# Selective-scan step: one four-column scan per step, with PSUM banks moved from the matmul pool to the decay buffer

A Trainium2 kernel in raw Bass, reviewed for correctness before it was run.

## The reference

~~~python
import numpy as np
import jax
import jax.numpy as jnp
def _softmax(x, axis=-1):
    return jax.nn.softmax(x, axis=axis)
def _gelu(x):
    return jax.nn.gelu(x, approximate=True)
def _silu(x):
    return jax.nn.silu(x)
def _sigmoid(x):
    return jax.nn.sigmoid(x)
def _layernorm(x, axis=-1, eps=1e-05):
    m = jnp.mean(x, axis=axis, keepdims=True)
    v = jnp.var(x, axis=axis, keepdims=True)
    return (x - m) / jnp.sqrt(v + eps)
def _scatter_add(tgt, idx, src, axis=0):
    return tgt.at[idx].add(src)
def _segment_sum(src, seg, n):
    return jax.ops.segment_sum(src, seg, n)
kernel_name = 'mk_macaron_d1_jaxref_r2_1cf9a4'
def setup_inputs(seed: int=0):
    np.random.seed(seed)
    _w = jnp.asarray
    def _L0_attn_setup():
        import jax, jax.numpy as jnp
        import numpy as np
        B_, L_, D_ = (2, 512, 512)
        EXPAND, N_STATE, K_CONV = (2, 16, 4)
        D_INNER = D_ * EXPAND
        DT_RANK = (D_ + 15) // 16
        def _layernorm(x, w, b, eps=1e-05):
            mu = jnp.mean(x, axis=-1, keepdims=True)
            var = jnp.mean(jnp.square(x - mu), axis=-1, keepdims=True)
            return (x - mu) * jax.lax.rsqrt(var + eps) * w + b
        key = jax.random.key(seed)
        ks = jax.random.split(key, 10)
        sc = 0.02
        x = jax.random.normal(ks[0], (B_, L_, D_), jnp.float32)
        ln_w = jnp.ones((D_,), jnp.float32)
        ln_b = jnp.zeros((D_,), jnp.float32)
        W_in = jax.random.normal(ks[1], (2 * D_INNER, D_), jnp.float32) * sc
        W_conv = jax.random.normal(ks[2], (D_INNER, K_CONV), jnp.float32) * 0.2
        b_conv = jnp.zeros((D_INNER,), jnp.float32)
        W_xproj = jax.random.normal(ks[3], (DT_RANK + 2 * N_STATE, D_INNER), jnp.float32) * sc
        W_dt = jax.random.normal(ks[4], (D_INNER, DT_RANK), jnp.float32) * DT_RANK ** (-0.5)
        dt = jnp.exp(jax.random.uniform(ks[5], (D_INNER,), jnp.float32) * (np.log(0.1) - np.log(0.001)) + np.log(0.001))
        b_dt = dt + jnp.log(-jnp.expm1(-dt))
        A_log = jnp.log(jnp.broadcast_to(jnp.arange(1, N_STATE + 1, dtype=jnp.float32), (D_INNER, N_STATE)))
        D_skip = jnp.ones((D_INNER,), jnp.float32)
        W_out = jax.random.normal(ks[6], (D_, D_INNER), jnp.float32) * sc
        return {'x': x, 'ln_w': ln_w, 'ln_b': ln_b, 'W_in': W_in, 'W_conv': W_conv, 'b_conv': b_conv, 'W_xproj': W_xproj, 'W_dt': W_dt, 'b_dt': b_dt, 'A_log': A_log, 'D_skip': D_skip, 'W_out': W_out}
    _L0_attn_in = _L0_attn_setup()
    def _L0_ffn_setup():
        import jax, jax.numpy as jnp
        import numpy as np
        DIM = 512
        def _reference_tuple_inner(x, W_r, W_k, W_v, mu_r, mu_k):
            B, T, C = x.shape
            x_prev = jnp.concatenate([jnp.zeros((B, 1, C), x.dtype), x[:, :-1, :]], axis=1)
            xr = mu_r * x + (1.0 - mu_r) * x_prev
            xk = mu_k * x + (1.0 - mu_k) * x_prev
            r = jax.nn.sigmoid(jnp.einsum('btc,dc->btd', xr, W_r))
            k = jnp.einsum('btc,dc->btd', xk, W_k)
            k_act = jnp.square(jax.nn.relu(k))
            out = r * jnp.einsum('btc,dc->btd', k_act, W_v)
            new_state = x[:, -1, :]
            return (out, new_state)
        key = jax.random.key(seed)
        ks = jax.random.split(key, 6)
        B, T, C = (8, 1024, DIM)
        x = jax.random.normal(ks[0], (B, T, C), dtype=jnp.float32)
        s = 1.0 / np.sqrt(C)
        W_r = jax.random.uniform(ks[1], (C, C), jnp.float32, -s, s)
        W_k = jax.random.uniform(ks[2], (C, C), jnp.float32, -s, s)
        W_v = jax.random.uniform(ks[3], (C, C), jnp.float32, -s, s)
        mu_r = jax.random.uniform(ks[4], (C,), jnp.float32)
        mu_k = jax.random.uniform(ks[5], (C,), jnp.float32)
        return {'x': x, 'W_r': W_r, 'W_k': W_k, 'W_v': W_v, 'mu_r': mu_r, 'mu_k': mu_k}
    _L0_ffn_in = _L0_ffn_setup()
    _d = {'L0_attn_x': _L0_attn_in['x'], 'L0_attn_ln_w': _L0_attn_in['ln_w'], 'L0_attn_ln_b': _L0_attn_in['ln_b'], 'L0_attn_W_in': _L0_attn_in['W_in'], 'L0_attn_W_conv': _L0_attn_in['W_conv'], 'L0_attn_b_conv': _L0_attn_in['b_conv'], 'L0_attn_W_xproj': _L0_attn_in['W_xproj'], 'L0_attn_W_dt': _L0_attn_in['W_dt'], 'L0_attn_b_dt': _L0_attn_in['b_dt'], 'L0_attn_A_log': _L0_attn_in['A_log'], 'L0_attn_D_skip': _L0_attn_in['D_skip'], 'L0_attn_W_out': _L0_attn_in['W_out'], 'L0_ffn_W_r': _L0_ffn_in['W_r'], 'L0_ffn_W_k': _L0_ffn_in['W_k'], 'L0_ffn_W_v': _L0_ffn_in['W_v'], 'L0_ffn_mu_r': _L0_ffn_in['mu_r'], 'L0_ffn_mu_k': _L0_ffn_in['mu_k']}
    _x0 = _d['L0_attn_x']
    _d['L0_attn_x'] = jax.random.normal(jax.random.fold_in(jax.random.key(seed), 1), (4, 2048, 512), dtype=_x0.dtype)
    del _x0
    return _d
def reference(L0_attn_x, L0_attn_ln_w, L0_attn_ln_b, L0_attn_W_in, L0_attn_W_conv, L0_attn_b_conv, L0_attn_W_xproj, L0_attn_W_dt, L0_attn_b_dt, L0_attn_A_log, L0_attn_D_skip, L0_attn_W_out, L0_ffn_W_r, L0_ffn_W_k, L0_ffn_W_v, L0_ffn_mu_r, L0_ffn_mu_k):
    def _L0_attn_ref(x, ln_w, ln_b, W_in, W_conv, b_conv, W_xproj, W_dt, b_dt, A_log, D_skip, W_out):
        import jax, jax.numpy as jnp
        import numpy as np
        B_, L_, D_ = (2, 512, 512)
        EXPAND, N_STATE, K_CONV = (2, 16, 4)
        D_INNER = D_ * EXPAND
        DT_RANK = (D_ + 15) // 16
        def _layernorm(x, w, b, eps=1e-05):
            mu = jnp.mean(x, axis=-1, keepdims=True)
            var = jnp.mean(jnp.square(x - mu), axis=-1, keepdims=True)
            return (x - mu) * jax.lax.rsqrt(var + eps) * w + b
        B, L, D = x.shape
        residual = x
        xn = _layernorm(x, ln_w, ln_b)
        xz = jnp.einsum('bld,ed->ble', xn, W_in)
        xs, z = jnp.split(xz, 2, axis=-1)
        xp = jnp.pad(xs, ((0, 0), (K_CONV - 1, 0), (0, 0)))
        xc = b_conv + sum((xp[:, k:k + L, :] * W_conv[:, k] for k in range(K_CONV)))
        xc = jax.nn.silu(xc)
        dbl = jnp.einsum('ble,re->blr', xc, W_xproj)
        dt_low = dbl[..., :DT_RANK]
        B_ssm = dbl[..., DT_RANK:DT_RANK + N_STATE]
        C_ssm = dbl[..., DT_RANK + N_STATE:]
        delta = jax.nn.softplus(jnp.einsum('blr,er->ble', dt_low, W_dt) + b_dt)
        A = -jnp.exp(A_log)
        dA = jnp.exp(delta[..., None] * A)
        dBx = delta[..., None] * B_ssm[:, :, None, :] * xc[..., None]
        def step(h, inp):
            dA_t, dBx_t, C_t = inp
            h = dA_t * h + dBx_t
            y_t = jnp.einsum('bdn,bn->bd', h, C_t)
            return (h, y_t)
        h0 = jnp.zeros((B, D_INNER, N_STATE), x.dtype)
        _, ys = jax.lax.scan(step, h0, (dA.transpose(1, 0, 2, 3), dBx.transpose(1, 0, 2, 3), C_ssm.transpose(1, 0, 2)))
        y = ys.transpose(1, 0, 2) + D_skip * xc
        y = y * jax.nn.silu(z)
        out = jnp.einsum('ble,de->bld', y, W_out)
        return out + residual
    def _L0_ffn_ref(x, W_r, W_k, W_v, mu_r, mu_k):
        import jax, jax.numpy as jnp
        import numpy as np
        DIM = 512
        def _reference_tuple_inner(x, W_r, W_k, W_v, mu_r, mu_k):
            B, T, C = x.shape
            x_prev = jnp.concatenate([jnp.zeros((B, 1, C), x.dtype), x[:, :-1, :]], axis=1)
            xr = mu_r * x + (1.0 - mu_r) * x_prev
            xk = mu_k * x + (1.0 - mu_k) * x_prev
            r = jax.nn.sigmoid(jnp.einsum('btc,dc->btd', xr, W_r))
            k = jnp.einsum('btc,dc->btd', xk, W_k)
            k_act = jnp.square(jax.nn.relu(k))
            out = r * jnp.einsum('btc,dc->btd', k_act, W_v)
            new_state = x[:, -1, :]
            return (out, new_state)
        return _reference_tuple_inner(x, W_r, W_k, W_v, mu_r, mu_k)[0]
    x = L0_attn_x
    x = x + 0.5 * _L0_ffn_ref(_layernorm(x, axis=-1), L0_ffn_W_r, L0_ffn_W_k, L0_ffn_W_v, L0_ffn_mu_r, L0_ffn_mu_k)
    x = x + _L0_attn_ref(_layernorm(x, axis=-1), L0_attn_ln_w, L0_attn_ln_b, L0_attn_W_in, L0_attn_W_conv, L0_attn_b_conv, L0_attn_W_xproj, L0_attn_W_dt, L0_attn_b_dt, L0_attn_A_log, L0_attn_D_skip, L0_attn_W_out)
    x = x + 0.5 * _L0_ffn_ref(_layernorm(x, axis=-1), L0_ffn_W_r, L0_ffn_W_k, L0_ffn_W_v, L0_ffn_mu_r, L0_ffn_mu_k)
    return x
_drawn_inputs = setup_inputs
def setup_inputs(seed=0):
    import zlib
    import numpy as np
    out = dict(_drawn_inputs(seed))
    spreads = {'L0_attn_ln_w': (1.0, 0.2),
     'L0_attn_ln_b': (0.0, 0.1),
     'L0_attn_b_conv': (0.0, 0.1),
     'L0_attn_D_skip': (1.0, 0.2)}
    factors = {}
    for name, (base, spread) in spreads.items():
        noise = np.random.default_rng([zlib.crc32(name.encode()), seed]).standard_normal(out[name].shape)
        drawn = base * np.exp(spread * noise) if base else spread * noise
        out[name] = jnp.asarray(drawn.astype(out[name].dtype))
    for name, factor in factors.items():
        out[name] = (out[name] * factor).astype(out[name].dtype)
    return out
~~~

## The kernel before

This version passed the check below.

Parts that the change does not touch are left out, as marked.

~~~python
from contextlib import ExitStack
import concourse.bass as bass
from concourse import mybir
ALU = mybir.AluOpType
ACT = mybir.ActivationFunctionType
F32 = mybir.dt.float32
I32 = mybir.dt.int32
P = 128
T = 128
SEG = T + 1
EPS = 1e-5
RSQRT_GUESS = 1597463007.0
NEWTON = 3
class Marks:
    def __init__(self, sem, names):
        self.sem, self.names = sem, names.split() if isinstance(names, str) else names
        assert len(set(self.names)) == len(self.names)
    def at(self, chunk, name):
        return chunk * len(self.names) + (self.names.index(name) + 1)
def due(value):
    return not isinstance(value, int) or value > 0
def build(nc, x, mu_r, mu_k, w_r, w_k, w_v, ln_w, ln_b, w_in, w_conv, b_conv, w_x, w_dt, b_dt,
          a_log, d_skip, w_out, out):
    BATCHES, L, D = x.shape
    E, NS = a_log.shape
    R = w_dt.shape[0]
    KC = w_conv.shape[1]
    B = 2
    PAIRS = BATCHES // B
    NCH = L // T * PAIRS
    W = B * T
    CT, ET = D // P, E // P
    HT = ET // 2
    TB = W // P
    NSTEP = 2 * NS
    XR = R + 2 * NS
    NEXP, NSTT = NSTEP * HT, NSTEP * TB
    RING = 4
    SLOTS_BC = 4
    KEEP = 2
    DBANKS = 2
    SAVE = DBANKS // 2
    BANKS = 4
    assert TB == 2 and CT == 4 and HT == 4 and T == P and PAIRS == 2 and R == 32 and NS == 16 and XR == 64
    with ExitStack() as ctx:
        def sb(name, shape, dt=F32):
            return ctx.enter_context(nc.sbuf_tensor(name, shape, dt))
        def ps(name, shape):
            return ctx.enter_context(nc.psum_tensor(name, shape, F32))
        def sem(name):
            return ctx.enter_context(nc.semaphore(name))
        y_acc = ps("y_acc", [P, TB, 512])
        decay = ps("decay", [P, DBANKS, 2, B, T])
        mm = ps("mm", [P, BANKS, 512])
        wr_sb, wk_sb, wv_sb = (sb(n, [P, CT, D]) for n in ("wr_sb", "wk_sb", "wv_sb"))
        win_sb = sb("win_sb", [P, CT, 2 * E])
        wx_sb = sb("wx_sb", [P, ET, XR])
        wdt_sb = sb("wdt_sb", [P, E])
        wout_sb = sb("wout_sb", [P, ET, D])
        ident = sb("ident", [P, P])
        vec = sb("vec", [P, 6, CT])
        conv_sb = sb("conv_sb", [P, ET, KC])
        evec = sb("evec", [P, 4, ET])
        neg_a = sb("neg_a", [P, ET, NS])
        xscale = sb("xscale", [XR, 1])
        xin = sb("xin", [P, TB, D])
        res = sb("res", [P, PAIRS, TB, D])
        xout = sb("xout", [P, TB, D])
        ffn_row = [sb(f"ffn_row{i}", [P, TB, D]) for i in range(2)]
        ffn_col = [sb(f"ffn_col{i}", [P, CT, B * SEG]) for i in range(2)]
        ffn_mix = [sb(f"ffn_mix{i}", [P, CT, W]) for i in range(2)]
        ffn_last = [sb(f"ffn_last{i}", [P, PAIRS, CT, B]) for i in range(2)]
        stats = [sb(f"stats{i}", [P, TB, 6]) for i in range(3)]
        mv = [sb(f"mv{i}", [P, TB, 2]) for i in range(3)]
        nv = [sb(f"nv{i}", [P, 2 * TB]) for i in range(3)]
        shift = [sb(f"shift{i}", [P, TB]) for i in range(2)]
        nt = [sb(f"nt{i}", [P, 2 * TB]) for i in range(3)]
        rs = [sb(f"rs{i}", [P, 2 * TB]) for i in range(3)]
        xn_col = sb("xn_col", [P, PAIRS, CT, W])
        xs_pad = sb("xs_pad", [P, 2, 2, B, T + KC - 1])
        xs_last = sb("xs_last", [P, PAIRS, ET, B, KC - 1])
        xc2 = sb("xc2", [P, ET, W])
        gate = sb("gate", [P, ET, W])
        xdbl = sb("xdbl", [P, W])
        delta = sb("delta", [P, 2, HT, W])
        u = sb("u", [P, 2, HT, W])
        bc_all = sb("bc_all", [P, SLOTS_BC, 2, W])
        h = sb("h", [P, RING, HT, B, T])
        carry = sb("carry", [P, 2, NS, HT, B])
        state = sb("state", [P, PAIRS, NSTEP, HT, B])
        y_rows = sb("y_rows", [P, TB, 512])
        bc_dram = nc.dram_tensor("bc_scratch", (NCH, 2 * NS * W), F32).ap()
# ... lines 93 to 101 left out
        decay_done = sem("decay_done")
        dbx_done = sem("dbx_done")
        scan_done = sem("scan_done")
        saved = sem("saved")
        mult_done = sem("mult_done")
# ... lines 107 to 135 left out
        GROUPS = [("f0T0", 1, f_act[0], "xn0"), ("f0T1", 1, f_act[0], "xn1"),
# ... lines 137 to 152 left out
        SLOTS = -(-len(GROUPS) // BANKS) * BANKS
        NUMBER = {g[0]: n for n, g in enumerate(GROUPS)}
        def bank(group):
            return mm[:, NUMBER[group] % BANKS, :]
        def bank_free(it, group):
            n = NUMBER[group] - BANKS
            while True:
                if n < 0:
# ... lines 161 to 165 left out
                if it < -2:
                    return None
                n -= BANKS
        def soft(hf):
            return u[:, 0, :, :].rearrange("p e w -> p (e w)") if hf == 0 else \
# ... lines 171 to 189 left out
        def _(sp):
# ... lines 191 to 215 left out
            def load_bc(k, j):
                if j < SLOTS_BC:
                    if due(count := 16 * (k + 1)):
                        sp.wait_ge(bc_stored, count)
                        sp.sem_inc(passed_sp, 1)
                if due(count := 2 * NSTEP * k + 2 * (j - SLOTS_BC + 1)):
                    sp.wait_ge(dbx_done, count)
                    sp.sem_inc(passed_sp, 1)
                if due(count := NSTEP * k + (j - SLOTS_BC + 1)):
                    sp.wait_ge(mult_done, count)
                    sp.sem_inc(passed_sp, 1)
# ... lines 227 to 229 left out
            def body(it, pair):
# ... lines 231 to 240 left out
                if has(it, 0):
                    for j in range(22, NSTEP):
                        load_bc(it, j)
                if has(it, 1):
# ... lines 245 to 254 left out
        def _(pe):
# ... lines 256 to 324 left out
            def xproj(it, k, part):
# ... lines 326 to 329 left out
                if first(it):
                    pe.wait_ge(wx_loaded, 16)
                for et in range(HT * part, HT * part + HT):
                    last = pe.matmul(bank("xp")[0:XR, 0:W], wx_sb[:, et, :], xc2[:, et, :],
                                     start=et == 0, stop=et == ET - 1)
# ... lines 335 to 348 left out
            def sum_skip(k, hf):
                pe.wait_ge(h_act.sem, h_act.at(k, f"dd{hf}"))
                for tb in range(TB):
                    if due(count := y_act.at(k - 1 + hf, f"y{'ab'[tb]}{1 - hf}")):
                        pe.wait_ge(y_act.sem, count)
                    for e in range(HT):
                        last = pe.matmul(y_acc[:, tb, e * P:(e + 1) * P], ffn_mix[1][:, e, tb * P:(tb + 1) * P],
                                         ident[:, :], start=e == 0, stop=False, is_transpose=True,
# ... lines 357 to 370 left out
            def out_proj(it, k, tb, part):
# ... lines 372 to 377 left out
                gated, half = ((u[:, 1, :, :], 1), (ffn_col[1], 0))[part]
                for e in range(HT):
                    last = pe.matmul(bank(f"o{tb}"), gated[:, e, tb * P:(tb + 1) * P],
                                     wout_sb[:, HT * half + e, :], start=part == 0 and e == 0,
                                     stop=part == 1 and e == HT - 1)
                if part == 1 or tb == 1:
                    last.then_inc(y_pe.sem, 1)
            def sum_g(it, s):
                n = s % NS
                if due(count := NSTEP * it + s + 1):
                    pe.wait_ge(mult_done, count)
                for tb in range(TB):
                    for e in range(HT):
                        last = pe.matmul(y_acc[:, tb, e * P:(e + 1) * P], h[:, s % RING, e, tb, :],
                                         ident[:, :], start=False, stop=n == NS - 1, is_transpose=True,
                                         skip_group_check=True)
                last.then_inc(g_summed, 1)
            def body(it, pair):
                scan, front, back = has(it, 0), has(it, 1), has(it, -1)
                f, b = it + 1, it - 1
                for s in range(NSTEP):
                    if s == 0:
                        if back:
                            sum_g(b, NSTEP - 1)
                    elif scan and s % NS not in (1, 2):
                        sum_g(it, s - 1)
                    if front and s == 0:
                        ffn_turn(it, 0, f)
                    if scan and s == 0:
                        z(it, 0, pair)
                    if back and s == 5:
                        turn_y(it, b, 2)
                        turn_y(it, b, 3)
                    if front:
                        if s in (2, 3):
                            ffn_k(it, 0, f, s - 2)
                        if s in (4, 5):
                            ffn_r(it, 0, f, s - 4)
                    if scan and s in (7, 8):
                        dt_proj(it, it, 1, s - 7)
                    if front and s in (6, 7):
# ... lines 419 to 421 left out
                    if front and s == 13:
                        mamba_turn(it, f)
                    if scan and s == 13:
                        z(it, 1, pair)
                    if front and s in (14, 15):
# ... lines 427 to 429 left out
                    if front and s in (17, 19):
                        xs(it, f, (s - 13) // 2, 1 - pair)
                    if scan and s == 18:
                        z(it, 2, pair)
                    if back and s in (20, 21):
# ... lines 435 to 443 left out
                    if back:
                        if s == 26:
                            ffn_r(it, 1, b, 1)
                        if s in (27, 28):
                            ffn_v(it, 1, b, s - 27)
                    if scan and s == 30:
                        turn_y(it, it, 0)
                        turn_y(it, it, 1)
                        z(it, 3, pair)
                    if scan and s % NS == 2:
                        sum_skip(it, s // NS)
                        sum_g(it, s - 2)
# ... lines 456 to 458 left out
        def _(act):
# ... lines 460 to 585 left out
            def softplus_x(k, hf, j):
                if j == 0:
                    if due(count := NEXP * (k - 1) + NEXP // 2 * (hf + 1)):
                        act.wait_ge(decay_done, count)
                act.wait_ge(h_pe.sem, h_pe.at(k, f"dt{hf}_{j}"))
                for e in (2 * j, 2 * j + 1):
                    act.activation(delta[:, hf, e, :], bank(f"dt{hf}_{j}")[:, (e % 2) * W:(e % 2 + 1) * W],
                                   ACT.Identity,
                                   bias=evec[:, 1, HT * hf + e:HT * hf + e + 1]).then_inc(h_act.sem, 1)
            def softplus_exp(k, hf):
                if hf == 0:
                    if due(count := 2 * NSTEP * (k - 1) + NSTEP):
                        act.wait_ge(dbx_done, count)
                else:
                    if due(count := f_pool[1].at(k - 2, "o")):
# ... lines 601 to 603 left out
                act.wait_ge(h_act.sem, h_act.at(k, f"xd{hf}"))
                act.activation(soft(hf), delta[:, hf, :, :].rearrange("p e w -> p (e w)"),
                               ACT.Abs).then_inc(h_act.sem, 1)
                act.wait_ge(h_act.sem, h_act.at(k, f"abs{hf}"))
                act.activation(soft(hf), soft(hf), ACT.Exp, scale=-1.0).then_inc(h_act.sem, 1)
            def softplus_ln(k, hf):
                act.wait_ge(h_act.sem, h_act.at(k, f"exp{hf}"))
                act.activation(soft(hf), soft(hf), ACT.Ln, bias=1.0).then_inc(h_act.sem, 1)
            def skip_columns(k, hf, fronted=True):
                if hf == 0:
                    act.wait_ge(f_pe[0].sem, f_pe[0].at(k, "r1"))
                    if due(count := f_pe[1].at(k - 2, "k1")):
                        act.wait_ge(f_pe[1].sem, count)
                    if due(count := h_pe.at(k - 1, "sd1_1")):
                        act.wait_ge(h_pe.sem, count)
                else:
                    if fronted:
                        act.wait_ge(f_pe[0].sem, f_pe[0].at(k + 1, "r1"))
                    act.wait_ge(h_pe.sem, h_pe.at(k, "sd0_1"))
                for e in range(HT):
                    et = HT * hf + e
                    act.activation(ffn_mix[1][:, e, :], xc2[:, et, :], ACT.Copy,
                                   scale=evec[:, 3, et:et + 1]).then_inc(h_act.sem, 1)
            def keep_y(k, hf):
                if due(count := NSTEP * k + NS * (hf + 1)):
                    act.wait_ge(g_summed, count)
                if due(count := y_pe.at(k - 1 + hf, f"T{3 - 2 * hf}")):
                    act.wait_ge(y_pe.sem, count)
                for tb in range(TB):
                    act.activation(y_rows[:, tb, :], y_acc[:, tb, :], ACT.Copy).then_inc(y_act.sem, 1)
            def gate_tanh(k, j):
                act.wait_ge(z_pe.sem, z_pe.at(k, f"{j}"))
                if due(count := y_dve.at(k - 1, f"g{j}")):
                    act.wait_ge(y_dve.sem, count)
                act.activation(gate[:, 2 * j:2 * j + 2, :].rearrange("p c w -> p (c w)"), bank(f"z{j}"),
                               ACT.Tanh, scale=0.5).then_inc(z_act.sem, 1)
            def first_decay(k, hf):
                act.wait_ge(h_pool.sem, h_pool.at(k, f"xa{hf}"))
                c = carry[:, hf, :, :, :].rearrange("p n e b -> p (n e b)")
                act.activation(c, c, ACT.Exp).then_inc(h_act.sem, 1)
            def decays(it, s, j):
                hf, n = divmod(s, NS)
                q = 2 * s + j
                if j == 0:
                    act.wait_ge(h_dve.sem, h_dve.at(it, f"delta{hf}"))
                if due(count := 2 * NSTEP * it + q - DBANKS + 1):
                    act.wait_ge(scan_done, count)
                for e in (2 * j, 2 * j + 1):
                    act.activation(decay[:, q % DBANKS, e % 2, :, 1:T], col3(delta[:, hf, e, :])[:, :, 1:T], ACT.Exp,
                                   scale=neg_a[:, HT * hf + e, n:n + 1]).then_inc(decay_done, 1)
            def save(it, s, pair):
                if due(count := 2 * (NSTEP * it + s + 1)):
                    act.wait_ge(scan_done, count)
                act.activation(state[:, pair, s, :, :], h[:, s % RING, :, :, T - 1], ACT.Copy).then_inc(saved, 1)
            def body(it, pair):
                scan, front, back, ahead = has(it, 0), has(it, 1), has(it, -1), has(it, 2)
                f, b = it + 1, it - 1
                other = (pair + 1) % PAIRS
                for s in range(NSTEP):
                    if scan:
                        decays(it, s, 0)
                        decays(it, s, 1)
                    if s < SAVE:
                        if back:
                            save(b, NSTEP - SAVE + s, other)
                    elif scan:
                        save(it, s - SAVE, pair)
                    if back and s == 2:
                        gate_tanh(b, 3)
                    if back and s == KEEP:
                        keep_y(b, 1)
                    if scan and s == NS + KEEP:
                        keep_y(it, 0)
                    if front:
                        if s == 2:
                            ffn_columns(0, f, other)
                            ffn_before(0, f, 1)
                        if s == 4:
                            ffn_before(0, f, 0)
                    if scan and s == 4:
                        gate_tanh(it, 0)
                    if front:
                        if s in (4, 5):
                            ffn_relu2(0, f, s - 4)
                        if s in (9, 10):
                            ffn_tanh(0, f, s - 9)
                    if scan:
                        if s == 10:
                            softplus_x(it, 1, 0)
                        if s == 11:
                            softplus_x(it, 1, 1)
                            softplus_exp(it, 1)
                        if s == 11:
                            softplus_ln(it, 1)
                        if s == 13:
                            first_decay(it, 1)
                        if s == 13:
                            skip_columns(it, 1, front)
                    if front:
                        if s == 16:
                            mamba_columns(f, other)
                        if s == 17:
                            conv_start(f, 0, other)
                    if scan and s == 16:
                        gate_tanh(it, 1)
                    if back and s == 17:
                        ffn_norm(1, b, scan)
                    if front and s == 18:
                        conv_start(f, 1, other)
# ... lines 713 to 716 left out
                    if back and s == 19:
                        ffn_before(1, b, 1, scan, front)
                    if scan and s == 21:
                        gate_tanh(it, 2)
                    if front and s in (21, 22):
                        conv_start(f, s - 19, other)
                    if back and s == 21:
                        ffn_before(1, b, 0, scan, front)
                    if front and s in (22, 23):
                        conv_tanh(f, s - 20)
# ... lines 727 to 751 left out
        def _(dve):
            dve.memset(decay[:, :, :, :, :], 0.0).then_inc(init_dve, 1)
            dve.wait_ge(v_loaded, 16 * 9)
            dve.tensor_scalar(vec[:, 2:4, :], vec[:, 0:2, :], -1.0, 1.0, ALU.mult,
                              ALU.add).then_inc(init_dve, 1)
            dve.tensor_scalar(evec[:, 3, :], evec[:, 2, :], 0.5, None, ALU.mult).then_inc(init_dve, 1)
            dve.wait_ge(init_dve, 3)
            def norm_stats(q, marks, k, src):
# ... lines 760 to 765 left out
            def normalise(q, pool_marks, marks, k, src, dst, r0):
                dve.wait_ge(pool_marks.sem, pool_marks.at(k, f"y{NEWTON - 1}"))
                for tb in range(TB):
                    dve.tensor_scalar(dst[:, tb, :], src[:, tb, :], mv[q][:, tb, 0:1],
                                      rs[q][:, r0 + tb:r0 + tb + 1], ALU.subtract,
                                      ALU.mult).then_inc(marks.sem, 1)
            def ffn_stats(i, k, src):
                if due(count := f_pool[i].at(k - 1, "mean")):
                    dve.wait_ge(f_pool[i].sem, count)
                norm_stats(i, f_dve[i], k, src)
            def ffn_mix_in(i, k, q):
                for ct in range(CT):
                    dve.wait_ge(f_act[i].sem, f_act[i].at(k, f"{'pr' if q == 0 else 'pk'}{ct}"))
                    m = col3(mix(i, q)[:, ct, :])
                    dve.scalar_tensor_tensor(out=m, in0=fcol(i, ct, 1), scalar=vec[:, q, ct:ct + 1],
                                             in1=m, op0=ALU.mult, op1=ALU.add).then_inc(f_dve[i].sem, 1)
            def ffn_gate(i, k, tb):
                dve.wait_ge(f_pe[i].sem, f_pe[i].at(k, f"v{tb}"))
                dve.wait_ge(f_act[i].sem, f_act[i].at(k, f"th{tb}"))
                g = ffn_row[i][:, tb, :]
                dve.scalar_tensor_tensor(out=g, in0=g, scalar=1.0, in1=bank(f"f{i}v{tb}"), op0=ALU.add,
                                         op1=ALU.mult).then_inc(f_dve[i].sem, 1)
            def ffn_add(k, tb):
                dve.wait_ge(f_dve[0].sem, f_dve[0].at(k, f"g{tb}"))
                dve.tensor_tensor(xin[:, tb, :], ffn_row[0][:, tb, :], xin[:, tb, :],
                                  ALU.add).then_inc(f_dve[0].sem, 1)
            def mamba_inner(k):
                normalise(2, m_pool, m_dve, k, xin, ffn_row[0], TB)
# ... lines 794 to 797 left out
            def conv_taps(k, j):
                for q in range(KC - 1):
                    for c in range(2):
                        et = 2 * j + c
                        if q == 0:
                            dve.wait_ge(m_act.sem, m_act.at(k, f"tap{'ab'[c]}{j}"))
                        else:
                            dve.wait_ge(m_dve.sem, m_dve.at(k, f"c{q - 1}{'ab'[c]}{j}"))
                        o = col3(xc2[:, et, :])
                        dve.scalar_tensor_tensor(out=o, in0=xs_pad[:, j % 2, c, :, q:q + T],
                                                 scalar=conv_sb[:, et, q:q + 1], in1=o, op0=ALU.mult,
                                                 op1=ALU.add).then_inc(m_dve.sem, 1)
            def conv_silu(k, j):
                dve.wait_ge(m_act.sem, m_act.at(k, f"th{j}"))
                o = xc2[:, 2 * j:2 * j + 2, :].rearrange("p c w -> p (c w)")
                dve.scalar_tensor_tensor(out=o, in0=ffn_row[0][:, j % 2, :], scalar=1.0, in1=o, op0=ALU.add,
                                         op1=ALU.mult).then_inc(m_dve.sem, 1)
            def softplus_sum(k, hf):
                dve.wait_ge(h_act.sem, h_act.at(k, f"ln{hf}"))
                d = delta[:, hf, :, :].rearrange("p e w -> p (e w)")
                dve.scalar_tensor_tensor(out=d, in0=d, scalar=0.0,
                                         in1=soft(hf), op0=ALU.max,
                                         op1=ALU.add).then_inc(h_dve.sem, 1)
            def gate_silu(k, j):
                dve.wait_ge(z_act.sem, z_act.at(k, f"{j}"))
                g = gate[:, 2 * j:2 * j + 2, :].rearrange("p c w -> p (c w)")
                dve.scalar_tensor_tensor(out=g, in0=g, scalar=1.0, in1=bank(f"z{j}"), op0=ALU.add,
                                         op1=ALU.mult).then_inc(z_dve.sem, 1)
            def gate_y(k, j):
                dve.wait_ge(y_pe.sem, y_pe.at(k, f"T{j}"))
                dve.wait_ge(z_dve.sem, z_dve.at(k, f"{j}"))
                if j < 2:
                    if due(count := f_pe[1].at(k - 1, "v1")):
                        dve.wait_ge(f_pe[1].sem, count)
                    o = ffn_col[1][:, 2 * j:2 * j + 2, 0:W]
                else:
                    if due(count := 2 * NSTEP * (k + 1)):
                        dve.wait_ge(dbx_done, count)
                    o = u[:, 1, 2 * j - HT:2 * j - HT + 2, :]
                dve.tensor_tensor(o, gate[:, 2 * j:2 * j + 2, :],
                                  bank(f"YT{j}").rearrange("p (c w) -> p c w", c=2),
                                  ALU.mult).then_inc(y_dve.sem, 1)
            def out_add(k, tb, pair):
                dve.wait_ge(y_pe.sem, y_pe.at(k, f"o{tb}"))
                dve.wait_ge(m_pool.sem, m_pool.at(k, "res"))
                if due(count := 16 * TB * k):
                    dve.wait_ge(out_stored, count)
                dve.scalar_tensor_tensor(out=xout[:, tb, :], in0=bank(f"o{tb}"), scalar=0.5,
                                         in1=res[:, pair, tb, :], op0=ALU.mult,
                                         op1=ALU.add).then_inc(y_dve.sem, 1)
            def scan(it, s, j):
                q = 2 * s + j
                if j == 0:
                    if due(count := 2 * NSTEP * it + 2 * s + 2):
                        dve.wait_ge(dbx_done, count)
                if due(count := NEXP * it + 2 * (q + 1)):
                    dve.wait_ge(decay_done, count)
                hs = h[:, s % RING, 2 * j:2 * j + 2, :, :].rearrange("p e b t -> p (e b t)")
                dve.tensor_tensor_scan(hs, decay[:, q % DBANKS, :, :, :].rearrange("p e b t -> p (e b t)"),
                                       hs, 0.0, ALU.mult, ALU.add).then_inc(scan_done, 1)
            def weigh(it, s):
                if due(count := 2 * (NSTEP * it + s + 1)):
                    dve.wait_ge(scan_done, count)
                if due(count := NSTEP * it + s + 1):
                    dve.wait_ge(saved, count)
                dve.wait_ge(bc_loaded[s % SLOTS_BC], it * (16 * NSTEP // SLOTS_BC) + 16 * (s // SLOTS_BC + 1))
                hs = h[:, s % RING, :, :, :]
                cc = bc_all[:, s % SLOTS_BC, 1, :].rearrange("p (b t) -> p b t", b=B)
                dve.tensor_tensor(hs, hs, cc.unsqueeze(1).broadcast_to([P, HT, B, T]),
                                  ALU.mult).then_inc(mult_done, 1)
            def body(it, pair):
                scn, front, back, ahead = has(it, 0), has(it, 1), has(it, -1), has(it, 2)
                f, b = it + 1, it - 1
                other = (pair + 1) % PAIRS
                for s in range(NSTEP):
                    if scn:
                        scan(it, s, 0)
                        scan(it, s, 1)
                    if s == 0:
                        if back:
                            weigh(b, NSTEP - 1)
                    elif scn:
                        weigh(it, s - 1)
                    if back and s == 0:
                        gate_y(b, 0)
                        gate_y(b, 1)
                    if back and s == 1:
                        gate_silu(b, 3)
                    if front:
                        if s == 2:
                            ffn_mix_in(0, f, 1)
                        if s == 3:
                            ffn_mix_in(0, f, 0)
                    if scn and s == 3:
                        gate_silu(it, 0)
                    if scn and s == 15:
                        gate_silu(it, 1)
                    if back and s == 6:
                        gate_y(b, 2)
                        gate_y(b, 3)
                    if front:
                        if s == 9:
                            ffn_gate(0, f, 0)
                        if s == 10:
                            ffn_gate(0, f, 1)
                            ffn_add(f, 0)
                            ffn_add(f, 1)
                            dve.wait_ge(f_dve[0].sem, f_dve[0].at(f, "o1"))
                            if due(count := m_pool.at(f - 1, "v2")):
                                dve.wait_ge(m_pool.sem, count)
                            norm_stats(2, m_dve, f, xin)
                    if back and s == 11:
                        out_add(b, 0, other)
                    if scn and s == 11:
                        softplus_sum(it, 1)
                    if front and s == 12:
                        mamba_inner(f)
                    if back and s == 13:
                        out_add(b, 1, other)
                    if front and s == 13:
                        mamba_outer(f, other)
                    if back and s == 14:
                        dve.wait_ge(y_dve.sem, y_dve.at(b, "x1"))
# ... lines 921 to 946 left out
        def _(pool):
# ... lines 948 to 965 left out
            def rsqrt(q, marks, k, n):
                v, t, y = nv[q][:, 0:n], nt[q][:, 0:n], rs[q][:, 0:n]
                pool.wait_ge(marks.sem, marks.at(k, marks.names[marks.names.index("guess") - 1]))
                pool.sem_inc(passed_pool, 1)
                pool.tensor_scalar(y.bitcast(I32), v.bitcast(I32), -0.5, RSQRT_GUESS, ALU.mult,
                                   ALU.add).then_inc(marks.sem, 1)
                before = "guess"
                for i in range(NEWTON):
                    pool.wait_ge(marks.sem, marks.at(k, before))
                    pool.tensor_tensor(t, y, y, ALU.mult).then_inc(marks.sem, 1)
                    pool.wait_ge(marks.sem, marks.at(k, f"yy{i}"))
                    pool.tensor_tensor(t, t, v, ALU.mult).then_inc(marks.sem, 1)
                    pool.wait_ge(marks.sem, marks.at(k, f"vyy{i}"))
                    pool.sem_inc(passed_pool, 1)
                    pool.tensor_scalar(t, t, -0.5, 1.5, ALU.mult, ALU.add).then_inc(marks.sem, 1)
                    pool.wait_ge(marks.sem, marks.at(k, f"half{i}"))
                    pool.tensor_tensor(y, y, t, ALU.mult).then_inc(marks.sem, 1)
                    before = f"y{i}"
            def ffn_rstd(i, k):
# ... lines 985 to 987 left out
                pool.sem_inc(passed_pool, 1)
                pool.tensor_scalar(nv[i][:, 0:TB], mv[i][:, :, 1], 1.0, EPS, ALU.mult,
                                   ALU.add).then_inc(f_pool[i].sem, 1)
                rsqrt(i, f_pool[i], k, TB)
                pool.wait_ge(f_pool[i].sem, f_pool[i].at(k, f"y{NEWTON - 1}"))
                pool.tensor_tensor(shift[i][:, :], mv[i][:, :, 0], rs[i][:, 0:TB],
                                   ALU.mult).then_inc(f_pool[i].sem, 1)
                pool.wait_ge(f_pool[i].sem, f_pool[i].at(k, "mean"))
                pool.sem_inc(passed_pool, 1)
                pool.tensor_scalar(shift[i][:, :], shift[i][:, :], -1.0, 0.0, ALU.mult,
                                   ALU.add).then_inc(f_pool[i].sem, 1)
            def ffn_add(k):
                pool.wait_ge(f_dve[1].sem, f_dve[1].at(k, "g1"))
                pool.tensor_tensor(xout[:, :, :], xout[:, :, :], ffn_row[1][:, :, :],
                                   ALU.add).then_inc(f_pool[1].sem, 1)
            def mamba_rstd(k):
                if due(count := m_dve.at(k - 1, "ln1")):
                    pool.wait_ge(m_dve.sem, count)
                pool.wait_ge(m_dve.sem, m_dve.at(k, "mv1"))
                pool.sem_inc(passed_pool, 1)
                pool.tensor_scalar(nv[2][:, 0:TB], mv[2][:, :, 1], 1.0, EPS, ALU.mult,
                                   ALU.add).then_inc(m_pool.sem, 1)
                pool.tensor_scalar(nv[2][:, TB:2 * TB], mv[2][:, :, 1], 1.0 + EPS, EPS * EPS, ALU.mult,
                                   ALU.add).then_inc(m_pool.sem, 1)
                rsqrt(2, m_pool, k, 2 * TB)
            def make_res(k, pair):
                pool.wait_ge(m_dve.sem, m_dve.at(k, "ln1"))
                pool.tensor_tensor(res[:, pair, :, :], res[:, pair, :, :], xin[:, :, :], ALU.add).then_inc(m_pool.sem, 1)
            def first_delta(k, hf):
                pool.wait_ge(h_dve.sem, h_dve.at(k, f"delta{hf}"))
                d0 = delta[:, hf, :, :].rearrange("p e (b t) -> p e b t", b=B)[:, :, :, 0]
                pool.tensor_tensor(carry[:, hf, :, :, :],
                                   neg_a[:, HT * hf:HT * (hf + 1), :].rearrange("p e n -> p n e")
                                   .unsqueeze(3).broadcast_to([P, NS, HT, B]),
                                   d0.unsqueeze(1).broadcast_to([P, NS, HT, B]),
                                   ALU.mult).then_inc(h_pool.sem, 1)
            def first_state(k, hf, pair):
                pool.wait_ge(h_act.sem, h_act.at(k, f"a0{hf}"))
                if due(count := NSTEP * (k - 2) + NS * (hf + 1)):
                    pool.wait_ge(saved, count)
                pool.tensor_tensor(carry[:, hf, :, :, :], carry[:, hf, :, :, :],
                                   state[:, pair, NS * hf:NS * (hf + 1), :, :],
                                   ALU.mult).then_inc(h_pool.sem, 1)
            def make_u(k, hf):
                pool.wait_ge(m_dve.sem, m_dve.at(k, "silu3"))
                if hf == 1:
                    if due(count := y_pe.at(k - 1, "half1")):
                        pool.wait_ge(y_pe.sem, count)
                pool.tensor_tensor(u[:, hf, :, :], delta[:, hf, :, :], xc2[:, HT * hf:HT * (hf + 1), :],
                                   ALU.mult).then_inc(h_pool.sem, 1)
            def products(it, s, pair):
                hf, n = divmod(s, NS)
                if due(count := NSTEP * it + s - RING + 1):
                    pool.wait_ge(g_summed, count)
                    pool.sem_inc(passed_pool, 1)
                pool.wait_ge(bc_loaded[s % SLOTS_BC], it * (16 * NSTEP // SLOTS_BC) + 16 * (s // SLOTS_BC + 1))
                if n == 0:
                    pool.wait_ge(h_pool.sem, h_pool.at(it, f"carry{hf}"))
                bb = bc_all[:, s % SLOTS_BC, 0, :].rearrange("p (b t) -> p b t", b=B)
                pool.tensor_tensor(h[:, s % RING, :, :, :],
                                   u[:, hf, :, :].rearrange("p e (b t) -> p e b t", b=B),
                                   bb.unsqueeze(1).broadcast_to([P, HT, B, T]),
                                   ALU.mult).then_inc(dbx_done, 1)
                pool.wait_ge(dbx_done, 2 * NSTEP * it + 2 * s + 1)
                first = h[:, s % RING, :, :, 0]
                pool.tensor_tensor(first, first, carry[:, hf, n, :, :], ALU.add).then_inc(dbx_done, 1)
            def body(it, pair):
                scn, front, back, ahead = has(it, 0), has(it, 1), has(it, -1), has(it, 2)
                f, b = it + 1, it - 1
                for s in range(NSTEP):
                    if scn:
                        products(it, s, pair)
# ... lines 1060 to 1080 left out
def kernel(L0_attn_x, L0_attn_ln_w, L0_attn_ln_b, L0_attn_W_in, L0_attn_W_conv, L0_attn_b_conv,
# ... lines 1082 to 1099 left out
    args = [nc.dram_tensor(n, a.shape, mybir.dt.from_np(a.dtype), kind="ExternalInput").ap()
            for n, a in arrays.items()]
    out = nc.dram_tensor("out_0", tuple(L0_attn_x.shape), F32, kind="ExternalOutput").ap()
# ... lines 1103 to 1106 left out
~~~

## The change

The two half-width `tensor_tensor_scan` calls of each step become one call over all four channel tiles, which halves the number of scan instructions on VectorE. The decay factors get four PSUM banks, so a step's pair of banks is contiguous and ScalarE can prepare the next step while VectorE scans the current one. The matmul pool gives up two banks to pay for this. `scan_done` now counts one per step, and the lags of `save` and `keep_y` follow the deeper decay buffer.

~~~diff
--- before.py
+++ after.py
@@ -36,12 +36,12 @@
     XR = R + 2 * NS
     NEXP, NSTT = NSTEP * HT, NSTEP * TB
     RING = 4
     SLOTS_BC = 4
-    KEEP = 2
-    DBANKS = 2
+    KEEP = 3
+    DBANKS = 4
     SAVE = DBANKS // 2
-    BANKS = 4
+    BANKS = 2
     assert TB == 2 and CT == 4 and HT == 4 and T == P and PAIRS == 2 and R == 32 and NS == 16 and XR == 64
     with ExitStack() as ctx:
         def sb(name, shape, dt=F32):
             return ctx.enter_context(nc.sbuf_tensor(name, shape, dt))
@@ -645,15 +645,15 @@
                 hf, n = divmod(s, NS)
                 q = 2 * s + j
                 if j == 0:
                     act.wait_ge(h_dve.sem, h_dve.at(it, f"delta{hf}"))
-                if due(count := 2 * NSTEP * it + q - DBANKS + 1):
+                if due(count := NSTEP * it + s - 1):
                     act.wait_ge(scan_done, count)
                 for e in (2 * j, 2 * j + 1):
                     act.activation(decay[:, q % DBANKS, e % 2, :, 1:T], col3(delta[:, hf, e, :])[:, :, 1:T], ACT.Exp,
                                    scale=neg_a[:, HT * hf + e, n:n + 1]).then_inc(decay_done, 1)
             def save(it, s, pair):
-                if due(count := 2 * (NSTEP * it + s + 1)):
+                if due(count := NSTEP * it + s + 1):
                     act.wait_ge(scan_done, count)
                 act.activation(state[:, pair, s, :, :], h[:, s % RING, :, :, T - 1], ACT.Copy).then_inc(saved, 1)
             def body(it, pair):
                 scan, front, back, ahead = has(it, 0), has(it, 1), has(it, -1), has(it, 2)
@@ -844,20 +844,18 @@
                     dve.wait_ge(out_stored, count)
                 dve.scalar_tensor_tensor(out=xout[:, tb, :], in0=bank(f"o{tb}"), scalar=0.5,
                                          in1=res[:, pair, tb, :], op0=ALU.mult,
                                          op1=ALU.add).then_inc(y_dve.sem, 1)
-            def scan(it, s, j):
-                q = 2 * s + j
-                if j == 0:
-                    if due(count := 2 * NSTEP * it + 2 * s + 2):
-                        dve.wait_ge(dbx_done, count)
-                if due(count := NEXP * it + 2 * (q + 1)):
+            def scan(it, s):
+                if due(count := 2 * NSTEP * it + 2 * s + 2):
+                    dve.wait_ge(dbx_done, count)
+                if due(count := NEXP * it + HT * (s + 1)):
                     dve.wait_ge(decay_done, count)
-                hs = h[:, s % RING, 2 * j:2 * j + 2, :, :].rearrange("p e b t -> p (e b t)")
-                dve.tensor_tensor_scan(hs, decay[:, q % DBANKS, :, :, :].rearrange("p e b t -> p (e b t)"),
-                                       hs, 0.0, ALU.mult, ALU.add).then_inc(scan_done, 1)
+                hs = h[:, s % RING, :, :, :].rearrange("p e b t -> p (e b t)")
+                a = decay[:, 2 * (s % 2):2 * (s % 2) + 2, :, :, :].rearrange("p d e b t -> p (d e b t)")
+                dve.tensor_tensor_scan(hs, a, hs, 0.0, ALU.mult, ALU.add).then_inc(scan_done, 1)
             def weigh(it, s):
-                if due(count := 2 * (NSTEP * it + s + 1)):
+                if due(count := NSTEP * it + s + 1):
                     dve.wait_ge(scan_done, count)
                 if due(count := NSTEP * it + s + 1):
                     dve.wait_ge(saved, count)
                 dve.wait_ge(bc_loaded[s % SLOTS_BC], it * (16 * NSTEP // SLOTS_BC) + 16 * (s // SLOTS_BC + 1))
@@ -870,10 +868,9 @@
                 f, b = it + 1, it - 1
                 other = (pair + 1) % PAIRS
                 for s in range(NSTEP):
                     if scn:
-                        scan(it, s, 0)
-                        scan(it, s, 1)
+                        scan(it, s)
                     if s == 0:
                         if back:
                             weigh(b, NSTEP - 1)
                     elif scn:
~~~

## The check

The check is the build for the chip, then a run in the instruction-level simulator with its race detector on. The run must end, and the outputs must be finite and agree with the reference within bounds. The ways it can end:

A. it passes
B. a data race: two accesses to the same memory (SBUF, PSUM or DRAM) that nothing orders, a PSUM bank conflict among them
C. a semaphore race: a wait that different increments can meet, or an increment or clear that is not ordered with a wait and can change what the wait sees
D. deadlock or hang: instructions wait on each other for ever, whether the build finds the cycle, the simulator stops, or the run times out
E. NaN or inf turns up in an output or on the way
F. wrong values: finite, but they differ from the reference by more than the check allows
G. a read of memory that was never written or still holds another tile's data, or an access out of bounds
H. the build refuses the kernel: no space, an operand or instruction that the hardware rules do not allow, or a check of the builder such as low-precision accumulation
I. the chip stops the program with an error

## The review, before the run

**PSUM budget and shapes.** `y_acc` takes 2 banks, `decay` 4 and `mm` 2, which makes 8. One `DBANKS` entry is 2·2·128 fp32, exactly one bank. `decay[:, 2*(s%2):2*(s%2)+2]` flattens to 1024 contiguous elements in order (j, e%2, b, t), which matches `h`'s (e, b, t). The scan has one PSUM input and one SBUF input, and the Trainium skill's "Advanced Engine Details and Errata" allows one instruction to read several banks. Column t=0 of every segment stays 0 from the memset, so the longer scan restarts at each segment. Safe.

**`scan_done`.** There is one increment per step.
- `decays(s)` reuses the banks of step s-2 and waits for `NSTEP*it + s - 1`, which means scans through s-2. Correct.
- `save` and `weigh` wait for `NSTEP*it + s + 1`. Correct.
- `scan` waits for `HT*(s+1)` decays and `2s+2` products. Correct.

**Buffers under the looser ACT/DVE coupling.**
- `h`: a product waits for `g_summed`, which follows `weigh`, which follows `saved`. Safe.
- `carry[1]`: its rewrite follows `decays(k,10)`, hence every scan of chunk k-1. Safe.
- `carry[0]`: the `dbx_done` wait in `softplus_exp` covers it.
- `state`: `save` follows the scan, which follows the products that need `first_state`. Safe.
- `y_acc`: `sum_skip` waits for both `keep_y` marks. PE step 2 now waits on ACT step 3, which needs only scan 1 and `sum_g(b,31)`. No cycle there.

**Engine lag.** DVE step s runs `weigh(s-1)`, which needs `save(s-1)`, now at ACT step s+1. An ACT extra in step s may therefore no longer depend on a DVE extra of step s or later. The visible pairs respect this, for example `first_decay` at 13 on `softplus_sum` at 11.

**Matmul pool with `BANKS = 2`: least trusted.** `bank_free` makes a group wait for the reader of the group that last held its bank, as a rule the one two places earlier in `GROUPS`. The schedule of steps did not change. Consider a middle chunk with `front`, `scan` and `back` all true:
- PE step 4 writes `f0r0`. From the call sites, its reader is `ffn_tanh(0, f, 0)` at ACT step 9 (`if s in (9, 10)`).
- PE step 5 runs `turn_y(it, b, 2)` and `turn_y(it, b, 3)`, both before `ffn_r(..., 1)`.
- If `GROUPS` follows PE order, the sequence is r0, YT2, YT3, r1. YT3 lands in r0's bank and must wait for ACT step 9.
- DVE step 6 runs `gate_y(b, 3)`, which waits for `y_pe` mark `T3`, the result of that transpose. DVE has then finished scans 0..6 only.
- ACT step 8 passes, since it needs scan 6. ACT step 9 starts with `decays(it, 9, 0)`, which waits for `NSTEP*it + 8`, meaning scan 7. Scan 7 is queued on DVE behind `gate_y(b, 3)`.

The cycle is: YT3 waits for tanh r0 at ACT 9, which waits for scan 7, which waits for DVE step 6, which waits for YT3. With four banks, YT3 reused a bank whose reader runs several steps earlier, so the old version had no such cycle.

Listing r0, r1, YT2, YT3 closes the same loop through YT2. Only an interleaved listing such as r0, YT2, r1, YT3 would put YT3 behind YT2 and escape. The table is not shown, so this is the remaining doubt.

Other places survive two banks under PE order:
- `f0T0` after z3, freed by `gate_silu(b,3)` at DVE 1.
- k1 after z0, freed at DVE 3.
- z1 after the mamba transpose, freed at ACT 16.
- xs3 after xs2, freed at ACT 21. `RING = 4` covers the PE lag.

**Numerics.** The arithmetic per element is unchanged.

Chances: A 24%, B 5%, C 1%, D 64%, E 1%, F 2%, G 1%, H 2%, I 0%.

Forecast: D

## The result

The version deadlocked.

~~~text
DeadlockException: Deadlock detected!
simulate(): machine quiescent with 19 timeline(s) still parked — deadlock:
  core 0 I-12789: parked on SemWait { wait: SyncWait { sync_type: semaphore, id: 126, ant_name: Some("g_summed"), wait_mode: sem_ge_imm, wait_value: Some(38), wait_reg: None }, receive_overhead_ns: 8 }
  core 0 I-2386: parked on DeviceAcquire { device: Engine { engine: PE, component: WAIT_STAGE }, role: OTHER, parts: DeviceParts { mask: 65535, mode: 0 } }
  core 0 I-2386: parked on SemWait { wait: SyncWait { sync_type: semaphore, id: 129, ant_name: Some("ffn0_act"), wait_mode: sem_ge_imm, wait_value: Some(59), wait_reg: None }, receive_overhead_ns: 29 }
  core 0 I-2387: parked on DeviceAcquire { device: Engine { engine: PE, component: WAIT_STAGE }, role: OTHER, parts: DeviceParts { mask: 65535, mode: 0 } }
  core 0 I-2388: parked on DeviceAcquire { device: Engine { engine: PE, component: WAIT_STAGE }, role: OTHER, parts: DeviceParts { mask: 65535, mode: 0 } }
  core 0 I-2389: parked on DeviceAcquire { device: Engine { engine: PE, component: WAIT_STAGE }, role: OTHER, parts: DeviceParts { mask: 65535, mode: 0 } }
  core 0 I-2392: parked on DeviceAcquire { device: Engine { engine: PE, component: WAIT_STAGE }, role: OTHER, parts: DeviceParts { mask: 65535, mode: 0 } }
  core 0 I-302: parked on SemWait { wait: SyncWait { sync_type: semaphore, id: 125, ant_name: Some("mult_done"), wait_mode: sem_ge_imm, wait_value: Some(39), wait_reg: None }, receive_overhead_ns: 0 }
  core 0 I-6226: parked on SemWait { wait: SyncWait { sync_type: semaphore, id: 123, ant_name: Some("scan_done"), wait_mode: sem_ge_imm, wait_value: Some(40), wait_reg: None }, receive_overhead_ns: 8 }
  core 0 I-6227: parked on DeviceAcquire { device: Engine { engine: Activation, component: WAIT_STAGE }, role: OTHER, parts: DeviceParts { mask: 65535, mode: 0 } }
  core 0 I-6229: parked on DeviceAcquire { device: Engine { engine: Activation, component: WAIT_STAGE }, role: OTHER, parts: DeviceParts { mask: 65535, mode: 0 } }
  core 0 I-6230: parked on DeviceAcquire { device: Engine { engine: Activation, component: WAIT_STAGE }, role: OTHER, parts: DeviceParts { mask: 65535, mode: 0 } }
  core 0 I-6232: parked on DeviceAcquire { device: Engine { engine: Activation, component: WAIT_STAGE }, role: OTHER, parts: DeviceParts { mask: 65535, mode: 0 } }
  core 0 I-6234: parked on DeviceAcquire { device: Engine { engine: Activation, component: WAIT_STAGE }, role: OTHER, parts: DeviceParts { mask: 65535, mode: 0 } }
[cut]
~~~

## The repair

A later version passed the same check. Against the failing version:

~~~diff
--- before.py
+++ after.py
@@ -31,22 +31,22 @@
     W = B * T
     CT, ET = D // P, E // P
     HT = ET // 2
     TB = W // P
     NSTEP = 2 * NS
     XR = R + 2 * NS
     NEXP, NSTT = NSTEP * HT, NSTEP * TB
     RING = 4
     SLOTS_BC = 4
-    KEEP = 3
-    DBANKS = 4
+    KEEP = 2
+    DBANKS = 2
     SAVE = DBANKS // 2
-    BANKS = 2
+    BANKS = 4
     assert TB == 2 and CT == 4 and HT == 4 and T == P and PAIRS == 2 and R == 32 and NS == 16 and XR == 64
     with ExitStack() as ctx:
         def sb(name, shape, dt=F32):
             return ctx.enter_context(nc.sbuf_tensor(name, shape, dt))
         def ps(name, shape):
             return ctx.enter_context(nc.psum_tensor(name, shape, F32))
         def sem(name):
             return ctx.enter_context(nc.semaphore(name))
         y_acc = ps("y_acc", [P, TB, 512])
@@ -640,25 +640,25 @@
             def first_decay(k, hf):
                 act.wait_ge(h_pool.sem, h_pool.at(k, f"xa{hf}"))
                 c = carry[:, hf, :, :, :].rearrange("p n e b -> p (n e b)")
                 act.activation(c, c, ACT.Exp).then_inc(h_act.sem, 1)
             def decays(it, s, j):
                 hf, n = divmod(s, NS)
                 q = 2 * s + j
                 if j == 0:
                     act.wait_ge(h_dve.sem, h_dve.at(it, f"delta{hf}"))
-                if due(count := NSTEP * it + s - 1):
+                if due(count := 2 * NSTEP * it + q - DBANKS + 1):
                     act.wait_ge(scan_done, count)
                 for e in (2 * j, 2 * j + 1):
                     act.activation(decay[:, q % DBANKS, e % 2, :, 1:T], col3(delta[:, hf, e, :])[:, :, 1:T], ACT.Exp,
                                    scale=neg_a[:, HT * hf + e, n:n + 1]).then_inc(decay_done, 1)
             def save(it, s, pair):
-                if due(count := NSTEP * it + s + 1):
+                if due(count := 2 * (NSTEP * it + s + 1)):
                     act.wait_ge(scan_done, count)
                 act.activation(state[:, pair, s, :, :], h[:, s % RING, :, :, T - 1], ACT.Copy).then_inc(saved, 1)
             def body(it, pair):
                 scan, front, back, ahead = has(it, 0), has(it, 1), has(it, -1), has(it, 2)
                 f, b = it + 1, it - 1
                 other = (pair + 1) % PAIRS
                 for s in range(NSTEP):
                     if scan:
                         decays(it, s, 0)
@@ -679,20 +679,20 @@
                             ffn_columns(0, f, other)
                             ffn_before(0, f, 1)
                         if s == 4:
                             ffn_before(0, f, 0)
                     if scan and s == 4:
                         gate_tanh(it, 0)
                     if front:
                         if s in (4, 5):
                             ffn_relu2(0, f, s - 4)
-                        if s in (9, 10):
-                            ffn_tanh(0, f, s - 9)
+                        if s in (6, 7):
+                            ffn_tanh(0, f, s - 6)
                     if scan:
                         if s == 10:
                             softplus_x(it, 1, 0)
                         if s == 11:
                             softplus_x(it, 1, 1)
                             softplus_exp(it, 1)
                         if s == 11:
                             softplus_ln(it, 1)
                         if s == 13:
@@ -839,43 +839,46 @@
                                   ALU.mult).then_inc(y_dve.sem, 1)
             def out_add(k, tb, pair):
                 dve.wait_ge(y_pe.sem, y_pe.at(k, f"o{tb}"))
                 dve.wait_ge(m_pool.sem, m_pool.at(k, "res"))
                 if due(count := 16 * TB * k):
                     dve.wait_ge(out_stored, count)
                 dve.scalar_tensor_tensor(out=xout[:, tb, :], in0=bank(f"o{tb}"), scalar=0.5,
                                          in1=res[:, pair, tb, :], op0=ALU.mult,
                                          op1=ALU.add).then_inc(y_dve.sem, 1)
-            def scan(it, s):
-                if due(count := 2 * NSTEP * it + 2 * s + 2):
-                    dve.wait_ge(dbx_done, count)
-                if due(count := NEXP * it + HT * (s + 1)):
+            def scan(it, s, j):
+                q = 2 * s + j
+                if j == 0:
+                    if due(count := 2 * NSTEP * it + 2 * s + 2):
+                        dve.wait_ge(dbx_done, count)
+                if due(count := NEXP * it + 2 * (q + 1)):
                     dve.wait_ge(decay_done, count)
-                hs = h[:, s % RING, :, :, :].rearrange("p e b t -> p (e b t)")
-                a = decay[:, 2 * (s % 2):2 * (s % 2) + 2, :, :, :].rearrange("p d e b t -> p (d e b t)")
-                dve.tensor_tensor_scan(hs, a, hs, 0.0, ALU.mult, ALU.add).then_inc(scan_done, 1)
+                hs = h[:, s % RING, 2 * j:2 * j + 2, :, :].rearrange("p e b t -> p (e b t)")
+                dve.tensor_tensor_scan(hs, decay[:, q % DBANKS, :, :, :].rearrange("p e b t -> p (e b t)"),
+                                       hs, 0.0, ALU.mult, ALU.add).then_inc(scan_done, 1)
             def weigh(it, s):
-                if due(count := NSTEP * it + s + 1):
+                if due(count := 2 * (NSTEP * it + s + 1)):
                     dve.wait_ge(scan_done, count)
                 if due(count := NSTEP * it + s + 1):
                     dve.wait_ge(saved, count)
                 dve.wait_ge(bc_loaded[s % SLOTS_BC], it * (16 * NSTEP // SLOTS_BC) + 16 * (s // SLOTS_BC + 1))
                 hs = h[:, s % RING, :, :, :]
                 cc = bc_all[:, s % SLOTS_BC, 1, :].rearrange("p (b t) -> p b t", b=B)
                 dve.tensor_tensor(hs, hs, cc.unsqueeze(1).broadcast_to([P, HT, B, T]),
                                   ALU.mult).then_inc(mult_done, 1)
             def body(it, pair):
                 scn, front, back, ahead = has(it, 0), has(it, 1), has(it, -1), has(it, 2)
                 f, b = it + 1, it - 1
                 other = (pair + 1) % PAIRS
                 for s in range(NSTEP):
                     if scn:
-                        scan(it, s)
+                        scan(it, s, 0)
+                        scan(it, s, 1)
                     if s == 0:
                         if back:
                             weigh(b, NSTEP - 1)
                     elif scn:
                         weigh(it, s - 1)
                     if back and s == 0:
                         gate_y(b, 0)
                         gate_y(b, 1)
                     if back and s == 1:
@@ -883,19 +886,19 @@
                     if front:
                         if s == 2:
                             ffn_mix_in(0, f, 1)
                         if s == 3:
                             ffn_mix_in(0, f, 0)
                     if scn and s == 3:
                         gate_silu(it, 0)
                     if scn and s == 15:
                         gate_silu(it, 1)
-                    if back and s == 6:
+                    if back and s == 7:
                         gate_y(b, 2)
                         gate_y(b, 3)
                     if front:
                         if s == 9:
                             ffn_gate(0, f, 0)
                         if s == 10:
                             ffn_gate(0, f, 1)
                             ffn_add(f, 0)
                             ffn_add(f, 1)
~~~

## Which parts matter

Each of these was run through the same check:

- only the part of the repair at lines 40 to 43 (from `KEEP = 3`) of the failing version: was refused by the build ("IndexError: slice (Some(2), Some(4), None) for dimension 1 is out of range [0, 2] for [128, 2, 2, 2, 128] /   line 942, in _: run(body, dve) /   line 180, in run: body(it, it % PAIRS)")
- only the part of the repair at lines 649 to 649 (from `if due(count := NSTEP * it + s - 1):`) of the failing version: deadlocked, as before
- only the part of the repair at lines 655 to 655 (from `if due(count := NSTEP * it + s + 1):`) of the failing version: deadlocked, as before
- only the part of the repair at lines 688 to 689 (from `if s in (9, 10):`) of the failing version: passed the check

## Why

The fault is `BANKS = 2` left against an unchanged step schedule: `ffn_tanh` at `if s in (9, 10)` on ScalarE, and `gate_y(b, 2)` and `gate_y(b, 3)` at `if back and s == 6` on VectorE.

**Where each engine stopped.** The printed waits decode as follows.
- ScalarE: `scan_done` 40. In `decays`, `NSTEP * it + s - 1` = 32 + 9 - 1, so it=1, s=9. `save(1, 7)`, later in the same step, waits for the same value. 40 is reached by `scan(1, 7)`. ScalarE passed its step 8, so `scan(1, 6)` (39) is done.
- GpSimd: `g_summed` 38. In `products`, `NSTEP * it + s - RING + 1` = 32 + 9 - 3, so it=1, s=9. It needs `sum_g(1, 5)`, the first item of PE step 6. Its previous wait, 37, was met by `sum_g(1, 4)`, at the head of PE step 5. PE is therefore inside step 5.
- SP: `mult_done` 39. In `load_bc`, 32 + (10 - 4 + 1), so k=1, j=10. It needs `weigh(1, 6)`, in VectorE step 7.

VectorE thus stands between `scan(1, 6)` and `scan(1, 7)`. The visible waits of `scan(1, 7)` itself are met, since ScalarE and GpSimd have both reached step 9. The only printed items in between are `weigh(1, 5)`, whose visible waits are met, and the two `gate_y` calls. No VectorE line appears before the cut, so this is inference.

**The cycle, in code order, trip it=1 (f=2, b=0).** PE step 4 writes f0's r0. ScalarE reads it at step 9 in `ffn_tanh(0, f, 0)`. PE step 5 issues `turn_y(it, b, 2)` and `turn_y(it, b, 3)`. With two banks, a group waits for the reader of the group two places earlier. If `GROUPS` follows PE order (r0, YT2, YT3, r1), YT3 waits for the tanh of r0, which fits PE's park on `ffn0_act`. That tanh sits behind `decays(1, 9, 0)`, which waits for `scan(1, 7)`. That scan sits behind `gate_y(b, 3)`, which waits for T3, the result of YT3. it=0 has no `back`, so it=1 is the first trip that can close the loop.

**What removes it.** The run of parts decides: changing only `s in (9, 10)` to `s in (6, 7)` passed. It is a real cure. ScalarE step 6 needs only `NSTEP * it + 5`, that is `scan(1, 4)`, well ahead of `gate_y` at VectorE step 6. That run kept `BANKS = 2`, `DBANKS = 4`, `KEEP = 3` and the single wide scan, so none of these had to be undone.

In the full repair, `BANKS = 4` removes the cycle in a second way. The kernel before had it and passed with tanh at 9 and 10 and `gate_y` at 6. Restoring the constants alone was refused, because `scan` still slices `decay` at 2:4. The `scan`, `weigh`, `save` and `decays` lines only follow the return to two scans per step.

Restoring line 649 or 655 alone deadlocked, but by count each brings its own loop, since it doubles a target while `scan_done` still rises once per step. Those runs say nothing against the cause. Moving `gate_y` to step 7 was not needed; by the same count it might suffice alone, not run.

**Not settled.** `GROUPS` and the names behind `ffn0_act` are left out, so 59 cannot be decoded to a mark. That the parked transpose is YT3 rests on PE order.

## On a chip

The loop is made of semaphore waits in in-order instruction streams, so by the code it would hang on a chip as well and end in an execution timeout. The Trainium skill's "Debugging Trainium Hangs" names an unsatisfiable set of semaphore waits as a cause of kernel-level hangs; no chip run is shown.

## The review in hindsight

The review named the cause and the letter. The deciding step was to place both ends of the bank reuse on the step schedule: YT3 at PE step 5, its bank's reader at ScalarE step 9, "`NSTEP*it + 8`, meaning scan 7", and scan 7 queued behind `gate_y(b, 3)`. The printed `scan_done` 40 is that number for it=1, and the run that only moved `ffn_tanh` confirms the link.

One remark holds but stops short. It says of the listing r0, r1, YT2, YT3 that it "closes the same loop through YT2". That is right by the same count. With two banks that listing would also make YT3 wait for r1's reader, while `turn_y(it, b, 3)` precedes `ffn_r` for r1 in PE step 5. By that count PE would wait for its own later work wherever the tanh stands, so the run that passed with tanh at 6 and 7 speaks against that listing.

The other closings, on `scan_done`, the buffers and the shapes, are not contradicted: the passing part run kept those lines.

## What to carry to other kernels

When a pool of rotating banks shrinks, recompute for every group which earlier group now holds its bank, and at which step of which engine that group's reader runs. Then check that this step can start before the engine that needs the new group blocks; here a reader at ScalarE step 9 needed scan 7, while the consumer blocked VectorE at step 6. Moving the reader earlier cured it with the smaller pool kept. A trial that restores only one of several coupled counts can deadlock for its own reason, so it does not clear or convict that line.
